# A change to a kernel

A Trainium2 kernel in Tile. Each change is traced through the code before it is run; then its result is given, and at the end why.

## The inputs

From the reference program:

~~~python
kernel_name = 'mk_gnn_ffn_d1_gnn_r8_7d8d88'
~~~

The reference program's inputs, by name, type and shape:

~~~text
x: float32 [1250, 512]
src: int32 [40000]
dst: int32 [40000]
L0_gnn_W1: float32 [512, 16]
L0_gnn_b1: float32 [16]
L0_gnn_W2: float32 [16, 512]
L0_gnn_b2: float32 [512]
L0_ffn_Wr: float32 [512, 8]
L0_ffn_br: float32 [8]
L0_ffn_W1: float32 [8, 512, 256]
L0_ffn_b1: float32 [8, 256]
L0_ffn_W2: float32 [8, 256, 512]
L0_ffn_b2: float32 [8, 512]
~~~

## The kernel

This version passes the check below.

~~~python
from contextlib import ExitStack
import concourse.bass as bass
import concourse.tile as tile
from concourse import mybir
from concourse.masks import make_identity
from concourse._compat import with_exitstack
F32 = mybir.dt.float32
F32R = mybir.dt.float32r
BF16 = mybir.dt.bfloat16
F16 = mybir.dt.float16
I32 = mybir.dt.int32
AF = mybir.ActivationFunctionType
ALU = mybir.AluOpType
AX = mybir.AxisListType
PSUM = bass.MemoryType.PSUM
DRAM = bass.MemoryType.DRAM
P = 125
NT = 10
N = P * NT
NCH = 320
BLOCKS = [(0, 128, 8), (128, 128, 12), (256, 64, 4)]
SPANS = [(0, 64, 6, 8), (64, 128, 8, 6), (128, 192, 10, 4), (192, 256, 12, 4), (256, 320, 4, 8)]
G = 16
ROFF = [0, 8, 20]
NREL = 24
PADL = 6
BW = 636
D = 512
KD = D // 128
F = 16
NE = 8
H = 256
EPS = 1e-5
LNC = [(0, 500), (500, 1000), (1000, 1250)]
C_R, C_W, C_M = F, F + NE, F + NE + F + 1
NA = C_M + 1
NS = 17
NS0 = 14
KZ = 65
KB = 32 + NE
NX = NA - C_R
DX = D + 2
NW = D + NX
@with_exitstack
def gnn_ffn_kernel(
    ctx: ExitStack,
    tc: tile.TileContext,
    x: bass.AP,
    xT: bass.AP,
    src: bass.AP,
    dst: bass.AP,
    g_w1: bass.AP,
    g_b1: bass.AP,
    g_w2: bass.AP,
    g_b2: bass.AP,
    f_wr: bass.AP,
    f_br: bass.AP,
    f_w1: bass.AP,
    f_b1: bass.AP,
    f_w2: bass.AP,
    f_b2: bass.AP,
    out: bass.AP,
):
    nc = tc.nc
    V = nc.vector
    A = nc.scalar
    MM = nc.tensor.matmul
    ctx.enter_context(tc.manual_schedule())
    ctx.enter_context(nc.allow_low_precision(reason="whole numbers, exact in their types"))
    const = ctx.enter_context(tc.tile_pool(name="const", bufs=1))
    dram = ctx.enter_context(tc.tile_pool(name="dram", bufs=1, space=DRAM))
    res = ctx.enter_context(tc.tile_pool(name="res", bufs=1))
    ps = ctx.enter_context(tc.tile_pool(name="ps", bufs=1, space=PSUM))
    rp = ctx.enter_context(tc.tile_pool(name="rp", bufs=1))
    build = ExitStack()
    Cp = build.enter_context(tc.tile_pool(name="Cp", bufs=1, side="right"))
    wk = build.enter_context(tc.tile_pool(name="wk", bufs=1, side="right"))
    edges = ExitStack()
    ed = edges.enter_context(tc.tile_pool(name="ed", bufs=1, side="right"))
    first = ExitStack()
    xp = first.enter_context(tc.tile_pool(name="xp", bufs=1))
    wtile = const.tile([128, 512], BF16, name="wtile")
    V.memset(wtile, 0.0)
    act0 = const.tile([128, 1], F32, name="act0")
    V.memset(act0, 1.0)
    A.activation(act0, act0, AF.Sqrt)
    def keep_warm(dest, n):
        for _ in range(n):
            MM(dest, wtile[:, :128], wtile[:, :dest.shape[1]], start=True, stop=True)
    pwarm = ps.tile([128, 512], F32, name="pwarm", tag="A", bufs=3)
    keep_warm(pwarm, 11)
    idx = {}
    for name, a in (("src", src), ("dst", dst)):
        idx[name] = const.tile([128, 3, P], I32, name=f"idx_{name}")
        nc.sync.dma_start(idx[name][:, 0:2, :],
                          a[64 * P:].rearrange("(b q p) -> q b p", b=2, p=P))
        nc.sync.dma_start(idx[name][:, 2, :], a[:128 * P].rearrange("(q p) -> q p", p=P))
    wa = const.tile([128, KD, NA], F32, name="wa")
    w17 = xp.tile([F + 1, D], F32, name="w17", tag="junk")
    nc.sync.dma_start(w17[:F], g_w2)
    nc.sync.dma_start(w17[F:], g_b2[None, :])
    nc.sync.dma_start(wa[:, :, :F], g_w1.rearrange("(k p) f -> p k f", p=128))
    nc.sync.dma_start(wa[:, :, C_R:C_W], f_wr.rearrange("(k p) e -> p k e", p=128))
    xs = res.tile([P, NT, D], F32, name="xs")
    xTs = xp.tile([128, KD, N], F32, name="xTs")
    for name, T0, T1 in (("T", 0, 1), ("x", 0, 1), ("T", 1, 2), ("x", 1, 2), ("T", 2, 3), ("x", 2, 5)):
        if name == "x":
            for p0, p1 in ((0, 112), (112, P)):
                nc.sync.dma_start(
                    xs[p0:p1, 2 * T0:2 * T1, :].rearrange("p (T j) d -> p T (j d)", j=2),
                    x.rearrange("(T p j) d -> p T (j d)", j=2, p=P)[p0:p1, T0:T1])
        else:
            n0, n1 = LNC[T0]
            nc.sync.dma_start(xTs[:, :, n0:n1], xT[:, :, n0:n1])
    w1 = res.tile([128, NE, KD, H], F32, name="w1")
    for e in range(NE):
        nc.sync.dma_start(w1[:, e], f_w1[e].rearrange("(k p) h -> p k h", p=128))
    ident = const.tile([128, 128], F32, name="ident")
    make_identity(nc, ident)
    identb = const.tile([128, 128], BF16, name="identb")
    A.copy(identb, ident)
    iota16 = ed.tile([128, 128, G], BF16, name="iota16")
    nc.gpsimd.iota(iota16, pattern=[[1, 128], [0, G]], base=0, channel_multiplier=0,
                   allow_small_or_imprecise_dtypes=True)
    ones512 = ed.tile([128, 128], F32, name="ones512")
    nc.gpsimd.memset(ones512, 1.0 / D)
    nc.gpsimd.memset(wa[:, :, C_M:], 1.0 / D)
    lim = const.tile([128, 3], F32, name="lim")
    nc.gpsimd.memset(lim[:64, 1:2], 9.0)
    nc.gpsimd.memset(lim[64:, 1:2], 11.0)
    nc.gpsimd.memset(lim[:64, 0:1], 5.0)
    nc.gpsimd.memset(lim[64:, 0:1], 7.0)
    nc.gpsimd.memset(lim[:64, 2:3], 3.0)
    nc.gpsimd.memset(lim[64:, 2:3], 8192.0)
    one = const.tile([128, 1], F32, name="one")
    nc.gpsimd.memset(one, 1.0)
    eps = const.tile([128, 1], F32, name="eps")
    nc.gpsimd.memset(eps, EPS)
    onesb = const.tile([128, 128], BF16, name="onesb")
    nc.gpsimd.memset(onesb, 1.0)
    iota_x = ed.tile([128, BW], F16, name="iota_x")
    nc.gpsimd.iota(iota_x, pattern=[[1, BW]], base=-PADL, channel_multiplier=0,
                   allow_small_or_imprecise_dtypes=True)
    iota_row = const.tile([128, 128], F32, name="iota_row")
    nc.gpsimd.iota(iota_row, pattern=[[1, 128]], base=0, channel_multiplier=0,
                   allow_small_or_imprecise_dtypes=True)
    iota_p = const.tile([128, 1], F32, name="iota_p")
    nc.gpsimd.iota(iota_p, pattern=[[0, 1]], base=0, channel_multiplier=1,
                   allow_small_or_imprecise_dtypes=True)
    iota_pi = const.tile([128, 1], I32, name="iota_pi")
    nc.gpsimd.iota(iota_pi, pattern=[[0, 1]], base=0, channel_multiplier=1)
    ta = const.tile([P, NT], F32, name="ta")
    nc.gpsimd.iota(ta.rearrange("p (T j) -> p T j", j=2), pattern=[[250, 5], [1, 2]], base=1,
                   channel_multiplier=2, allow_small_or_imprecise_dtypes=True)
    iota_s = const.tile([P, NS, NT], F32, name="iota_s")
    nc.gpsimd.iota(iota_s, pattern=[[1, NS], [0, NT]], base=0, channel_multiplier=0,
                   allow_small_or_imprecise_dtypes=True)
    gb1 = const.tile([P, F], F32, name="gb1")
    br = const.tile([P, NE], F32, name="br")
    wraw = xp.tile([KZ, NW], F32, name="wraw")
    fbr = xp.tile([KB, H + D], F32, name="fbr")
    nc.gpsimd.memset(wraw[:, :D], 0.0)
    nc.gpsimd.memset(fbr, 0.0)
    def late_loads():
        nc.sync.dma_start(gb1, g_b1[None, :].to_broadcast([P, F]))
        nc.sync.dma_start(br, f_br[None, :].to_broadcast([P, NE]))
        for i in range(3):
            nc.sync.dma_start(wraw[16 * i:16 * i + 16, :D], g_w2)
        for i in (48, 64):
            nc.sync.dma_start(wraw[i:i + 1, :D], g_b2[None, :])
        for i in (0, 32):
            nc.sync.dma_start(fbr[i:i + NE, :H], f_b1)
            nc.sync.dma_start(fbr[i:i + NE, H:], f_b2)
    isb = rp.tile([KB, 1], F32, name="isb")
    isi = rp.tile([KB, 1], I32, name="isi")
    reset = rp.tile([P, NE, NT], BF16, name="reset")
    reset_e = rp.tile([P, NT, NE], BF16, name="reset_e")
    tri = rp.tile([P, 128], BF16, name="tri")
    ones9 = rp.tile([128, NE + 1], F32, name="ones9")
    nti = rp.tile([128, NE + 1], I32, name="nti")
    wst = rp.tile([KZ, NW], F32R, name="wst")
    fb = rp.tile([KB, H + D], F32R, name="fb")
    z = rp.tile([P, NT, KZ], F32, name="z")
    def small_constants():
        V.tensor_scalar(isi, iota_pi[:KB], 31, None, op0=ALU.bitwise_and)
        V.tensor_scalar(tri, iota_row[:P], iota_p[:P], -1.0, op0=ALU.is_le, op1=ALU.mult)
        V.tensor_copy(isb, isi)
        V.memset(reset, 1.0)
        V.memset(reset_e, 1.0)
        V.memset(ones9, 1.0)
        V.memset(nti, 0)
        V.memset(reset[:, :, 0:1], 0.0)
        V.memset(reset_e[:, :, 0:1], 0.0)
        V.memset(z[:, :, 48:KZ], 0.0)
        V.memset(z[:, :, 48:KZ:16], 1.0)
        V.memset(a2[:, :, F:], 1.0)
    def weights_router():
        pwT = ps.tile([128, KD, KZ], F32, name="pwT", tag="m", bufs=3)
        for k in range(KD):
            nc.tensor.transpose(pwT[:, k, :], wraw[:, k * 128:(k + 1) * 128], ident[:KZ, :KZ])
        wT = xp.tile([128, KD, KZ], F32, name="wT")
        A.copy(wT, pwT)
        pwr = ps.tile([KZ, NX], F32, name="pwr", tag="m", bufs=3)
        for k in range(KD):
            MM(pwr, wT[:, k, :], wa[:, k, C_R:], start=(k == 0), stop=(k == KD - 1))
        A.copy(wraw[:, D:], pwr)
    def weights_parts():
        for w, raw, r0, r1 in ((wst, wraw, 32, 49), (fb, fbr, 32, KB)):
            A.copy(w, raw)
            V.tensor_sub(w[r0:r1], raw[r0:r1], w[r0:r1].bitcast(F32))
    def split_index(pool, i, name):
        half = pool.tile([128, 3, P], I32, name=f"half_{name}", tag=f"t0{name}")
        V.tensor_scalar(half, i, 1, None, op0=ALU.arith_shift_right)
        q = pool.tile([128, 3, P], I32, name=f"q_{name}", tag=f"t1{name}")
        V.tensor_scalar(q, half, 8389.0, None, op0=ALU.mult)
        par = pool.tile([128, 3, P], I32, name=f"par_{name}")
        V.tensor_scalar(par, i, 1, None, op0=ALU.bitwise_and)
        V.tensor_scalar(q, q, 20, None, op0=ALU.arith_shift_right)
        return half, q, par
    def index_lo(pool, half, q, name):
        lo = pool.tile([128, 3, P], BF16, name=f"lo_{name}")
        V.scalar_tensor_tensor(lo, q, -float(P), half, op0=ALU.mult, op1=ALU.add)
        return lo
    def index_hi(pool, q, par, name):
        hi = pool.tile([128, 3, P], BF16, name=f"hi_{name}")
        V.scalar_tensor_tensor(hi, q, 2.0, par, op0=ALU.mult, op1=ALU.add)
        return hi
    def by_edge(pool, v, name, dt):
        p_ = ps.tile([P, NCH], v.dtype, name=f"pe_{name}", tag="m", bufs=3)
        for b in range(3):
            m0, n, _ = BLOCKS[b]
            nc.tensor.transpose(p_[:, m0:m0 + n], v[:n, b, :],
                                (identb if v.dtype == BF16 else ident)[:n, :n])
        v_ = pool.tile([P, NCH], dt, name=f"e_{name}")
        A.copy(v_, p_)
        return v_
    def bc(v, n=F):
        return v[:, :, None].to_broadcast([P, NT, n])
    phc = res.tile([P, NT, NA], F32, name="phc")
    ss = res.tile([P, NT], F32, name="ss")
    a2 = res.tile([P, NT, F + 1], F32, name="a2")
    x1 = res.tile([P, 2, NT], F32, name="x1")
    r1 = res.tile([P, 2, NT], F32, name="r1")
    sc = res.tile([P, NT], F32, name="sc")
    dinv = r1[:, 0]
    dinv2 = res.tile([P, NT], F32, name="dinv2")
    b1d = res.tile([P, NT, F], F32, name="b1d")
    C = [Cp.tile([128, 10 * W, n], BF16, name=f"C{b}") for b, (m0, n, W) in enumerate(BLOCKS)]
    B = [Cp.tile([n, BW], BF16, name=f"B{b}") for b, (m0, n, W) in enumerate(BLOCKS)]
    cnt = [Cp.tile([n, W // 2, 2], BF16, name=f"cnt{b}") for b, (m0, n, W) in enumerate(BLOCKS)]
    flag = wk.tile([1, 1], I32, name="flag")
    half, q, par = split_index(ed, idx["src"], "f")
    lo = index_lo(ed, half, q, "f")
    e_lo = by_edge(ed, lo, "lo", BF16)
    dmin = ed.tile([128, 3], I32, name="dmin")
    V.tensor_reduce(dmin, idx["dst"], axis=AX.X, op=ALU.min)
    dm2 = ed.tile([128, 3], I32, name="dm2")
    V.tensor_scalar(dm2, dmin, 1, None, op0=ALU.arith_shift_right)
    nd20 = ed.tile([128, 3], F32, name="nd20")
    V.tensor_scalar(nd20, dm2, -20.0, None, op0=ALU.mult)
    hi = index_hi(ed, q, par, "f")
    rel10 = ed.tile([128, 3, P], BF16, name="rel10")
    for b in range(3):
        A.activation(rel10[:, b], idx["dst"][:, b], AF.Identity, scale=10.0, bias=nd20[:, b:b + 1])
    small_constants()
    cb = ed.tile([128, 3, P], BF16, name="cb")
    V.tensor_add(cb, rel10, hi)
    pw = ps.tile([128, KD, F + 1], F32, name="pw", tag="m", bufs=3)
    for k in range(KD):
        nc.tensor.transpose(pw[:, k, :], w17[:, k * 128:(k + 1) * 128], ident[:F + 1, :F + 1])
    e_cb = by_edge(ed, cb, "cb", BF16)
    A.copy(wa[:, :, C_W:C_M], pw)
    pc = ps.tile([128, C_M], F32, name="pc", tag="m", bufs=3)
    for k in range(KD):
        MM(pc, ones512, wa[:, k, :C_M], start=(k == 0), stop=(k == KD - 1))
    olo = [ed.tile([P, 128, G], BF16, name=f"olo{i}") for i in range(2)]
    ocb = [ed.tile([P, 120, G], BF16, name=f"ocb{i}") for i in range(2)]
    for i in range(2):
        nc.gpsimd.memset(olo[i][:, P:, :], 0.0)
    nc.gpsimd.memset(C[0][:, 60:80, 0:64], 0.0)
    nc.gpsimd.memset(C[1][:, 100:120, 0:64], 0.0)
    late_loads()
    groups = []
    for m0, m1, W, nb in SPANS:
        b = [i for i, (a, n, _) in enumerate(BLOCKS) if a <= m0 < a + n][0]
        groups += [(g, W, nb, b) for g in range(m0, m1, G)]
    chains = []
    def step(n):
        for _ in range(n):
            while chains:
                c = chains.pop(0)
                try:
                    next(c)
                except StopIteration:
                    continue
                chains.insert(min(2, len(chains)), c)
                break
    def onehots(i, n):
        g, W, nb, b = groups[i]
        V.tensor_tensor(olo[i % 2][:, :P, :], e_lo[:, None, g:g + G].to_broadcast([P, P, G]),
                        iota16[:P, :P, :], op=ALU.is_equal)
        step(n)
        V.tensor_tensor(ocb[i % 2][:, :10 * W, :],
                        e_cb[:, None, g:g + G].to_broadcast([P, 10 * W, G]),
                        iota16[:P, :10 * W, :], op=ALU.is_equal)
        step(n)
    def counts(i, warm=0):
        g, W, nb, b = groups[i]
        for s in range(0, G, nb):
            n = min(nb, G - s)
            pb = ps.tile([128, n, 10 * W], F32, name=f"pb{g}_{s}", tag="A", bufs=3)
            if s == 0:
                keep_warm(pb.rearrange("p c n -> p (c n)"), warm)
            for c in range(n):
                MM(pb[:, c, :], olo[i % 2][:, :, s + c], ocb[i % 2][:, :10 * W, s + c],
                   start=True, stop=True)
            mo = g + s - BLOCKS[b][0]
            A.copy(C[b][:, :10 * W, mo:mo + n], pb.rearrange("p c n -> p n c"))
    xw = wk.tile([NA, N], F32, name="xw")
    phs = {}
    nx0 = ed.tile([P, NT], F32, name="nx0")
    for t in range(0, NT, 2):
        nc.gpsimd.tensor_scalar(nx0[:, t:t + 2], xs[:, t:t + 2, 0], -1.0, None, op0=ALU.mult)
    def ln_w1(i):
        c, k = divmod(i, KD)
        n0, n1 = LNC[c]
        if k == 0:
            phs[c] = ps.tile([NA, 512], F32, name=f"ph{c}", tag="ph")
        MM(phs[c][:, :n1 - n0], wa[:, k, :], xTs[:, k, n0:n1], start=(k == 0), stop=(k == KD - 1))
        if k == KD - 1:
            A.copy(xw[:, n0:n1], phs[c][:, :n1 - n0])
    def ln_turn():
        pt = ps.tile([P, NT, NA], F32, name="pt", tag="pa")
        for t in range(NT):
            nc.tensor.transpose(pt[:, t, :], xw[:, t * P:t * P + P], ident[:NA, :NA])
        A.copy(phc, pt)
    junk = xp.tile([P, D], F32, name="junk", tag="junk")
    def ln_square(t):
        A.activation(junk, xs[:, t, :], AF.Square, bias=nx0[:, t:t + 1], accum_out=ss[:, t:t + 1])
    dm2f = ed.tile([128, 3], F32, name="dm2f")
    def count_rel(b, pcnt):
        m0, n, W = BLOCKS[b]
        ohr = ed.tile([P, W, n], BF16, name=f"ohr{b}", tag=("t0f", "ohr", "t1f")[b])
        V.tensor_tensor(
            ohr[:, :W, :n].rearrange("p w (g i) -> p w g i", i=G),
            e_rel[:, m0:m0 + n].rearrange("p (g i) -> p g i", i=G)[:, None].to_broadcast(
                [P, W, n // G, G]),
            iota16[:P, 0:10 * W:10, None, :].to_broadcast([P, W, n // G, G]), op=ALU.is_equal)
        for r in range(W):
            c = ROFF[b] + r
            MM(pcnt[:n, c:c + 1], ohr[:, r, :n], onesb[:P, :1], start=True, stop=True)
        A.copy(cnt[b].rearrange("p r j -> p (r j)"), pcnt[:n, ROFF[b]:ROFF[b] + W])
        V.tensor_scalar(B[b], iota_x[:n], dm2f[:n, b:b + 1], None, op0=ALU.is_equal)
    def window_ops(t):
        for b, (m0, n, W) in enumerate(BLOCKS):
            for r in range(W // 2):
                o = PADL + P * t - r
                yield b, r, B[b][:n, o:o + 128]
    def degree(pdeg, t):
        ops = list(window_ops(t))
        for i, (b, r, lhsT) in enumerate(ops):
            MM(pdeg[:, t, :], lhsT, cnt[b][:, r, :], start=(i == 0), stop=(i == len(ops) - 1))
    h3 = [wk.tile([P, NT, 3, F], BF16, name=f"h3_{i}") for i in range(2)]
    hf = wk.tile([P, NT, F], F32, name="hf")
    rest = wk.tile([P, NT, F], F32, name="rest")
    pa = {}
    JOBS = [(0, 0, 4), (0, 4, 8), (1, 0, 4), (1, 4, 8), (1, 8, 12), (2, 0, 4)]
    def first_parts(pdeg):
        V.tensor_scalar(x1[:, 0], pdeg[:P].rearrange("p t j -> p (t j)"), 1.0, None, op0=ALU.add)
        yield V.tensor_add(dm, phc[:, :, C_M], nx0)
        yield V.tensor_mul(dm, dm, dm)
        yield V.scalar_tensor_tensor(ss, dm, -float(D), ss, op0=ALU.mult, op1=ALU.add)
        V.tensor_scalar(x1[:, 1], ss, 1.0 / D, EPS, op0=ALU.mult, op1=ALU.add)
        yield A.activation(r1, x1, AF.Sqrt)
        yield
        yield V.reciprocal(r1, r1)
        yield V.tensor_mul(sc, r1[:, 0], r1[:, 1])
        V.tensor_mul(h3[0][:, :, 0, :], phc[:, :, :F], bc(sc))
        yield V.tensor_mul(hf, phc[:, :, :F], bc(sc))
        yield V.tensor_sub(rest, hf, h3[0][:, :, 0, :])
        yield V.tensor_copy(h3[0][:, :, 1, :], rest)
        yield V.tensor_sub(h3[0][:, :, 2, :], rest, h3[0][:, :, 1, :])
        yield V.tensor_mul(dinv2, dinv, dinv)
        yield V.tensor_mul(b1d, gb1[:, None, :].to_broadcast([P, NT, F]), bc(dinv))
    def window_sums(layer, q):
        b, r0, r1 = JOBS[q]
        n = BLOCKS[b][1]
        py = ps.tile([128, 10, 3, F], F32, name=f"py{layer}_{q}", tag="m", bufs=3)
        for r in range(r0, r1):
            for h in range(NT):
                MM(py[:n, r - r0].rearrange("p c f -> p (c f)"), C[b][:P, r * 10 + h, :],
                   h3[layer][:, h].rearrange("p c f -> p (c f)"), start=(h == 0),
                   stop=(h == NT - 1))
        return py
    def window_parts(layer, q, py):
        b, r0, r1 = JOBS[q]
        n, nr = BLOCKS[b][1], r1 - r0
        y = wk.tile([128, 4, F], F32, name=f"y{layer}_{q}", tag="y", bufs=4)
        y3 = wk.tile([128, 4, 3, F], BF16, name=f"y3{layer}_{q}", tag="y3", bufs=4)
        yield V.tensor_reduce(y[:n, :nr], py[:n, :nr].rearrange("p r c f -> p r f c"), axis=AX.X,
                              op=ALU.add)
        yield V.tensor_copy(y3[:n, :nr, 0, :], y[:n, :nr])
        yield V.tensor_sub(y[:n, :nr], y[:n, :nr], y3[:n, :nr, 0, :])
        yield V.tensor_copy(y3[:n, :nr, 1, :], y[:n, :nr])
        yield V.tensor_sub(y3[:n, :nr, 2, :], y[:n, :nr], y3[:n, :nr, 1, :])
        combine(layer, q, y3)
    def combine(layer, q, y3):
        b, r0, r1 = JOBS[q]
        n = BLOCKS[b][1]
        if q == 0:
            pa[layer] = ps.tile([128, 5, 2, 3, F], F32, name=f"pa{layer}", tag="pa")
        for r in range(r0, r1, 2):
            for t in range(5):
                o = PADL + P * t - r // 2
                MM(pa[layer][:, t].rearrange("p j c f -> p (j c f)"), B[b][:n, o:o + 128],
                   y3[:n, r - r0:r - r0 + 2].rearrange("p j c f -> p (j c f)"),
                   start=(q == 0 and r == r0 and t == 0), stop=False, skip_group_check=True)
    def loops(layer):
        MM(pa[layer].rearrange("p t j c f -> p (t j c f)"), identb[:P],
           h3[layer].rearrange("p t c f -> p (t c f)"), start=False, stop=True,
           skip_group_check=True)
        V.tensor_reduce(hf, pa[layer][:P].rearrange("p t j c f -> p (t j) f c"), axis=AX.X,
                        op=ALU.add)
    dd = dram.tile([N, DX], F32, name="dd")
    dm = ed.tile([P, NT], F32, name="dm")
    wid = ed.tile([128, 3], F32, name="wid")
    dmax = ed.tile([128, 3], F32, name="dmax")
    for i in range(len(groups)):
        onehots(i, 1 if i < 14 else 3)
        if i == 0:
            V.tensor_sub(wa[:, :, :C_M], wa[:, :, :C_M],
                         pc[:, None, :].to_broadcast([128, KD, C_M]))
        counts(i)
        if 1 <= i <= 6:
            ln_w1(2 * i - 2)
            ln_w1(2 * i - 1)
        for t in {1: (0,), 2: (1, 2), 3: (3, 4)}.get(i, (i + 1,) if 3 < i <= 8 else ()):
            ln_square(t)
        if i == 1:
            V.tensor_copy(dm2f, dm2)
            V.tensor_reduce(dmax, idx["dst"], axis=AX.X, op=ALU.max)
        if i == 2:
            e_rel = by_edge(ed, rel10, "rel", BF16)
            V.scalar_tensor_tensor(wid, dm2, -2.0, dmax, op0=ALU.mult, op1=ALU.add)
            pcnt = ps.tile([128, NREL], F32, name="pcnt", tag="m", bufs=3)
        if i in (3, 4, 5):
            count_rel(i - 3, pcnt)
        if i == 3:
            V.tensor_tensor(wid, wid, lim, op=ALU.is_gt)
            pv = ps.tile([1, 3], F32, name="pv", tag="m", bufs=3)
            MM(pv, one, wid, start=True, stop=True)
        if i == 5:
            V.tensor_reduce(flag, pv, axis=AX.X, op=ALU.max)
        if i == 7:
            ln_turn()
        if i == 6:
            pdeg = ps.tile([128, 5, 2], F32, name="pdeg", tag="m", bufs=3)
            for t in range(5):
                degree(pdeg, t)
        if i == 8:
            chains.append(first_parts(pdeg))
        if i == 9:
            weights_router()
        if i == 10:
            weights_parts()
        if i == 12:
            first.close()
            wp = ctx.enter_context(tc.tile_pool(name="wp", bufs=1, reuse_waits="tile"))
            w2 = wp.tile([128, NE, 2, D], F32R, name="w2")
            for e in range(NE):
                nc.sync.dma_start(w2[:, e].bitcast(F32),
                                  f_w2[e].rearrange("(m p) o -> p m o", p=128))
            nc.sync.dma_start(dd[:, :D], x)
        if 14 <= i:
            chains.append(window_parts(0, i - 14, window_sums(0, i - 14)))
    step(99)
    loops(0)
    pwarm = ps.tile([128, 512], F32, name="pwarm1", tag="A", bufs=3)
    keep_warm(pwarm, 13)
    edges.close()
    hp = ctx.enter_context(tc.tile_pool(name="hp", bufs=1, reuse_waits="tile"))
    w2h = hp.tile([128, NE, 2, D], F32R, name="w2h")
    for e in range(0, NE, 2):
        A.activation(w2h[:, e:e + 2], w2[:, e:e + 2].bitcast(F32), AF.Copy, scale=-1.0)
        nc.gpsimd.dma_start(w2[:, e:e + 2].bitcast(F32), w2h[:, e:e + 2].bitcast(F32),
                            accum_op=ALU.add)
    V.tensor_mul(hf, hf, bc(dinv2))
    V.tensor_add(hf, hf, b1d)
    V.tensor_scalar(h3[1][:, :, 0, :], hf, 0.0, None, op0=ALU.max)
    V.scalar_tensor_tensor(rest, hf, 0.0, h3[1][:, :, 0, :], op0=ALU.max, op1=ALU.subtract)
    V.tensor_copy(h3[1][:, :, 1, :], rest)
    V.tensor_sub(h3[1][:, :, 2, :], rest, h3[1][:, :, 1, :])
    for q in range(6):
        chains.append(window_parts(1, q, window_sums(1, q)))
        step(4)
    step(99)
    loops(1)
    V.tensor_mul(a2[:, :, :F], hf, bc(dinv))
    pwarm = ps.tile([128, 512], F32, name="pwarm2", tag="A", bufs=3)
    keep_warm(pwarm, 4)
    def general_path():
        with ExitStack() as gs:
            ga = gs.enter_context(tc.tile_pool(name="ga", bufs=1))
            gw = gs.enter_context(tc.tile_pool(name="gw", bufs=2))
            eg = {}
            for name in ("src", "dst"):
                half, q, par = split_index(ga, idx[name], f"g{name}")
                lo = index_lo(ga, half, q, f"g{name}")
                hi = index_hi(ga, q, par, f"g{name}")
                eg[name] = (by_edge(ga, lo, f"glo{name}", F32),
                            by_edge(ga, hi, f"ghi{name}", F32))
            def onehots(name, m, dt):
                lo, hi = eg[name]
                o = gw.tile([P, P], dt, name=f"o{name}{m}", tag=f"o{name}{dt}")
                V.tensor_scalar(o, iota_row[:P, :P], lo[:, m:m + 1], None, op0=ALU.is_equal)
                oh = gw.tile([P, NT], dt, name=f"oh{name}{m}", tag=f"oh{name}{dt}")
                V.tensor_scalar(oh, iota_row[:P, :NT], hi[:, m:m + 1], None, op0=ALU.is_equal)
                return o, oh
            pdeg = ps.tile([P, NT], F32, name="gpdeg", tag="ph")
            for m in range(NCH):
                o, oh = onehots("dst", m, BF16)
                MM(pdeg, o, oh, start=(m == 0), stop=(m == NCH - 1))
            gd = ga.tile([P, NT], F32, name="gd")
            V.tensor_scalar(gd, pdeg, 1.0, None, op0=ALU.add)
            A.activation(gd, gd, AF.Sqrt)
            V.reciprocal(gd, gd)
            V.tensor_mul(sc, gd, r1[:, 1])
            hs = ga.tile([P, NT, F], F32, name="ghs")
            V.tensor_mul(hs, phc[:, :, :F], bc(sc))
            h3 = ga.tile([P, NT, 3, F], BF16, name="gh3")
            rest = ga.tile([P, NT, F], F32, name="grest")
            for layer in range(2):
                V.tensor_copy(h3[:, :, 0, :], hs)
                V.tensor_sub(rest, hs, h3[:, :, 0, :])
                V.tensor_copy(h3[:, :, 1, :], rest)
                V.tensor_sub(h3[:, :, 2, :], rest, h3[:, :, 1, :])
                acc = ps.tile([P, NT, F], F32, name=f"gacc{layer}", tag="pa")
                for m in range(NCH):
                    o, oh = onehots("src", m, BF16)
                    pT = ps.tile([P, P], BF16, name=f"pT{layer}_{m}", tag="m", bufs=3)
                    nc.tensor.transpose(pT, o, identb[:P, :P])
                    oT = gw.tile([P, P], BF16, name=f"oT{layer}_{m}", tag="oT")
                    A.copy(oT, pT)
                    pg = ps.tile([P, NT, 3 * F], F32, name=f"pg{layer}_{m}", tag="A", bufs=3)
                    MM(pg.rearrange("p t f -> p (t f)"), oT, h3.rearrange("p t c f -> p (t c f)"),
                       start=True, stop=True)
                    pick = gw.tile([P, NT, 3 * F], F32, name=f"pick{layer}_{m}", tag="pick", bufs=1)
                    V.tensor_mul(pick, pg, bc(oh, 3 * F))
                    msg = gw.tile([P, F], F32, name=f"msg{layer}_{m}", tag="msg")
                    V.tensor_reduce(msg, pick.rearrange("p t (c f) -> p f c t", c=3), axis=AX.XY,
                                    op=ALU.add)
                    od, odh = onehots("dst", m, F32)
                    put = gw.tile([P, NT, F], F32, name=f"put{layer}_{m}", tag="put")
                    V.tensor_mul(put, bc(odh), msg[:, None, :].to_broadcast([P, NT, F]))
                    MM(acc.rearrange("p t f -> p (t f)"), od, put.rearrange("p t f -> p (t f)"),
                       start=(m == 0), stop=(m == NCH - 1))
                V.tensor_add(hs, acc, hs)
                V.tensor_mul(hs, hs, bc(gd))
                if layer == 0:
                    V.tensor_add(hs, hs, gb1[:, None, :].to_broadcast([P, NT, F]))
                    V.scalar_tensor_tensor(hs, hs, 0.0, bc(gd), op0=ALU.max, op1=ALU.mult)
            V.tensor_copy(a2[:, :, :F], hs)
    general = nc.values_load(flag[0:1, 0:1], min_val=0, max_val=128)
    build.close()
    with tc.If(general > 0):
        general_path()
    rt = ctx.enter_context(tc.tile_pool(name="rt", bufs=1, reuse_waits="tile"))
    MASK = -4096
    fp = ctx.enter_context(tc.tile_pool(name="fp", bufs=2, reuse_waits="tile"))
    iota_r = rt.tile([P, 128, NT], BF16, name="iota_r")
    nc.gpsimd.iota(iota_r, pattern=[[1, 128], [0, NT]], base=0, channel_multiplier=0,
                   allow_small_or_imprecise_dtypes=True)
    pwarm = ps.tile([128, 512], F32, name="pwarm3", tag="A", bufs=3)
    keep_warm(pwarm, 5)
    V.tensor_scalar(
        z[:, :, :64].rearrange("p t (i f) -> p t i f", f=32)[:, :, :, :F].bitcast(I32),
        a2[:, :, None, :F].to_broadcast([P, NT, 2, F]).bitcast(I32), MASK, None,
        op0=ALU.bitwise_and)
    V.tensor_sub(z[:, :, F:32], a2[:, :, :F], z[:, :, :F])
    zT = rt.tile([KZ, NT, P], F32R, name="zT")
    pax = ps.tile([P, NT, NX], F32, name="pax", tag="pa")
    for t0 in range(0, NT, 4):
        n = min(4, NT - t0)
        pz = ps.tile([KZ, 4, P], F32, name=f"pzT{t0}", tag="m", bufs=3)
        for i in range(n):
            nc.tensor.transpose(pz[:, i, :], z[:, t0 + i, :], ident[:P, :P])
        (V.tensor_copy if t0 == 4 else A.copy)(zT[:, t0:t0 + n, :], pz[:, :n, :])
    def add_d(t, engine):
        po = ps.tile([P, D], F32, name=f"pz{t}", tag="A", bufs=3)
        MM(po, zT[:, t, :], wst[:, :D], start=True, stop=True)
        (A.copy if engine is A else V.tensor_copy)(xs[:, t, :], po)
        if t % 2:
            nc.gpsimd.dma_start(
                dd[125 * (t - 1):125 * (t + 1), :D].rearrange("(p j) d -> p j d", j=2),
                xs[:, t - 1:t + 1, :], accum_op=ALU.add)
    add_d(0, V)
    add_d(1, A)
    for t in range(NT):
        MM(pax[:, t, :], zT[:, t, :], wst[:, D:], start=True, stop=True)
    add_d(2, V)
    add_d(3, A)
    st = rt.tile([P, NT, 2], F32, name="st")
    qf = rt.tile([P, NT, F + 2], F32, name="qf")
    V.tensor_copy(qf[:, :, F + 1], ss)
    V.scalar_tensor_tensor(qf[:, :, :F + 1], phc[:, :, C_W:C_M], 2.0, pax[:, :, NE:NE + F + 1],
                           op0=ALU.mult, op1=ALU.add)
    lg = rt.tile([P, NT, NE], F32, name="lg")
    V.tensor_add(lg, pax[:, :, :NE], phc[:, :, C_R:C_W])
    V.tensor_mul(qf[:, :, :F + 1], qf[:, :, :F + 1], a2)
    V.tensor_add(st[:, :, 0], pax[:, :, NX - 1], phc[:, :, C_M])
    sd = rt.tile([P, NT], F32, name="sd")
    V.tensor_reduce(sd, qf, axis=AX.X, op=ALU.add)
    A.activation(sd, sd, AF.Sqrt, scale=1.0 / D, bias=eps[:P])
    add_d(4, A)
    V.reciprocal(st[:, :, 1], sd)
    for j in range(2):
        nc.sync.dma_start(dd[:, D:].rearrange("(T p j) d -> j p T d", p=P, j=2)[j],
                          st.rearrange("p (T j) d -> j p T d", j=2)[j])
    for t in range(5, NT):
        add_d(t, A)
    bs = rt.tile([P, NT, NE], F32, name="bs")
    V.tensor_mul(bs, br[:, None, :].to_broadcast([P, NT, NE]), bc(sd, NE))
    V.tensor_add(lg, lg, bs)
    best = rt.tile([P, NT], F32, name="best")
    V.tensor_reduce(best, lg, axis=AX.X, op=ALU.max)
    key = rt.tile([P, NT, NE], F32, name="key")
    V.tensor_tensor(key, lg, bc(best, NE), op=ALU.is_equal)
    seen = rt.tile([P, NT, NE], F32, name="seen")
    V.tensor_tensor_scan(seen.rearrange("p t e -> p (t e)"),
                         reset_e.rearrange("p t e -> p (t e)"),
                         key.rearrange("p t e -> p (t e)"), 0.0, op0=ALU.mult, op1=ALU.add)
    mask = rt.tile([P, NE, NT], BF16, name="mask")
    V.scalar_tensor_tensor(mask.rearrange("p e t -> p t e"), seen, 1.0, key, op0=ALU.is_equal,
                           op1=ALU.mult)
    run = rt.tile([P, NE, NT], BF16, name="run")
    V.tensor_tensor_scan(run.rearrange("p e t -> p (e t)"), reset.rearrange("p e t -> p (e t)"),
                         mask.rearrange("p e t -> p (e t)"), 0.0, op0=ALU.mult, op1=ALU.add)
    pn = ps.tile([128, NE], F32, name="pn", tag="m", bufs=3)
    MM(pn, onesb[:P], run[:, :, NT - 1], start=True, stop=True)
    prk = ps.tile([128, NE, NT], F32, name="prk", tag="m", bufs=3)
    MM(prk.rearrange("p e t -> p (e t)"), onesb[:P], run.rearrange("p e t -> p (e t)"),
       start=True, stop=False)
    MM(prk.rearrange("p e t -> p (e t)"), tri, mask.rearrange("p e t -> p (e t)"),
       start=False, stop=True)
    V.tensor_scalar(nti[:, 1:], pn, 63.5, 1.0 / 128, op0=ALU.add, op1=ALU.mult)
    base = rt.tile([128, NE + 1], F32, name="base")
    V.tensor_tensor_scan(base, ones9, nti, 0.0, op0=ALU.mult, op1=ALU.add)
    slot = rt.tile([P, NE, NT], F32, name="slot")
    V.scalar_tensor_tensor(slot, base[:P, :NE, None].to_broadcast([P, NE, NT]), 128.0, prk[:P],
                           op0=ALU.mult, op1=ALU.add)
    ge = rt.tile([128, NS, NE], F32, name="ge")
    V.tensor_tensor(ge, iota_row[:, :NS, None].to_broadcast([128, NS, NE]),
                    base[:, None, 1:].to_broadcast([128, NS, NE]), op=ALU.is_ge)
    V.tensor_mul(slot, slot, mask)
    ej = rt.tile([128, NS], F32, name="ej")
    V.tensor_reduce(ej, ge, axis=AX.X, op=ALU.add)
    sl = rt.tile([P, NT], F32, name="sl")
    V.tensor_reduce(sl, slot.rearrange("p e t -> p t e"), axis=AX.X, op=ALU.add)
    sli = rt.tile([P, NT], I32, name="sli")
    V.tensor_scalar(sli, sl, -63.5, 1.0 / 128, op0=ALU.add, op1=ALU.mult)
    slb = rt.tile([P, NT], BF16, name="slb")
    V.scalar_tensor_tensor(slb, sli, -128.0, sl, op0=ALU.mult, op1=ALU.add)
    oht = rt.tile([P, NS, NT], F32, name="oht")
    V.tensor_tensor(oht, sli[:, None, :].to_broadcast([P, NS, NT]), iota_s, op=ALU.is_equal)
    ohr = rt.tile([P, 128, NT], F16, name="ohr")
    V.tensor_tensor(ohr, slb[:, None, :].to_broadcast([P, 128, NT]), iota_r, op=ALU.is_equal)
    tv = rt.tile([P, NS, NT], F16, name="tv")
    V.tensor_mul(tv, oht, ta[:, None, :].to_broadcast([P, NS, NT]))
    ptk = ps.tile([128, NS], F32, name="ptk", tag="m", bufs=3)
    for t in range(NT):
        MM(ptk, ohr[:, :, t], tv[:, :, t], start=(t == 0), stop=(t == NT - 1))
    pwarm = ps.tile([128, 512], F32, name="pwarm4", tag="A", bufs=3)
    keep_warm(pwarm, 16)
    gix = rt.tile([128, NS], I32, name="gix")
    V.tensor_scalar(gix, ptk, -1.0, 0.0, op0=ALU.add, op1=ALU.max)
    V.tensor_scalar(ej, ej, float(NE - 1), None, op0=ALU.min)
    eji = rt.tile([1, NS + 3], I32, name="eji")
    V.tensor_copy(eji[:, :NS], ej[0:1])
    V.tensor_copy(eji[:, NS:NS + 1], base[0:1, NE:])
    bsel = rt.tile([KB, NS, 128], F32R, name="bsel")
    bs0 = rt.tile([KB, NS], F32, name="bs0")
    V.tensor_scalar(bs0, ej[:KB], isb, None, op0=ALU.is_equal)
    A.copy(bsel, bs0[:, :, None].to_broadcast([KB, NS, 128]))
    emp = rt.tile([128, NS], F32, name="emp")
    V.tensor_scalar(emp, ptk, 0.0, 8192.0, op0=ALU.is_equal, op1=ALU.mult)
    six = rt.tile([128, NS], I32, name="six")
    V.scalar_tensor_tensor(six, ptk, -1.0, emp, op0=ALU.add, op1=ALU.add)
    scatters = []
    S = {}
    def gather(j):
        S["xg", j] = fp.tile([128, DX], F32, name=f"xg{j}", tag="xg", bufs=6)
        nc.gpsimd.indirect_dma_start(
            out=S["xg", j], out_offset=None, in_=dd,
            in_offset=bass.IndirectOffsetOnAxis(ap=gix[:, j:j + 1], axis=0))
    def norm(j):
        xg = S["xg", j]
        S["xn", j] = fp.tile([128, D], F32, name=f"xn{j}", tag="xn", bufs=3)
        V.tensor_scalar(S["xn", j], xg[:, :D], xg[:, D:D + 1], xg[:, D + 1:], op0=ALU.subtract,
                        op1=ALU.mult)
    def turn_x(j):
        pt = ps.tile([128, KD, 128], F32, name=f"pt{j}", tag="A", bufs=3)
        for k in range(KD):
            nc.tensor.transpose(pt[:, k, :], S["xn", j][:, k * 128:(k + 1) * 128], ident)
        S["xnT", j] = fp.tile([128, KD, 128], F32, name=f"xnT{j}", tag="xnT")
        A.copy(S["xnT", j], pt)
    def layer1(j):
        S["e", j] = e = nc.tensor.value_load(eji[0:1, j:j + 1], min_val=0, max_val=NE - 1)
        p1 = ps.tile([128, H], F32, name=f"p1{j}", tag="m", bufs=3)
        MM(p1, bsel[:, j, :], fb[:, :H], start=True, stop=False)
        for k in range(KD):
            MM(p1, S["xnT", j][:, k, :], w1[:, bass.ds(e, 1), k, :], start=False,
               stop=(k == KD - 1))
        S["h", j] = fp.tile([128, H], F32, name=f"h{j}", tag="h")
        A.activation(S["h", j], p1, AF.Relu)
    def turn_h(j):
        p_ = ps.tile([128, 2, 128], F32, name=f"ph{j}", tag="m", bufs=3)
        for m in range(2):
            nc.tensor.transpose(p_[:, m, :], S["h", j][:, m * 128:(m + 1) * 128], ident)
        S["hT", j] = hT = fp.tile([128, 3, 2, 128], F32R, name=f"hT{j}", tag="hT")
        A.copy(hT[:, 0], p_)
        A.activation(hT[:, 1], p_, AF.Copy, scale=-1.0)
        V.tensor_sub(hT[:, 2], hT[:, 0].bitcast(F32), p_)
    def layer2(j):
        p2 = ps.tile([128, D], F32, name=f"p2{j}", tag="A", bufs=3)
        MM(p2, bsel[:, j, :], fb[:, H:], start=True, stop=False)
        hT = S["hT", j]
        for m in range(2):
            for i, w in ((0, w2), (1, w2h), (2, w2h)):
                MM(p2, hT[:, i, m, :], w[:, bass.ds(S["e", j], 1), m, :], start=False,
                   stop=(m == 1 and i == 2))
        ot = fp.tile([128, D], F32, name=f"ot{j}", tag="ot", bufs=3)
        V.tensor_add(ot, S["xg", j][:, :D], p2)
        s_ = nc.gpsimd.indirect_dma_start(
            out=out, out_offset=bass.IndirectOffsetOnAxis(ap=six[:, j:j + 1], axis=0),
            in_=ot, in_offset=None, bounds_check=N - 1, oob_is_err=False)
        for o in scatters:
            tc.declare_no_dep(s_.ins, o.ins, reason="rows of other tokens")
        scatters.append(s_)
    def ffn(j0, j1):
        def on(f, j):
            if j0 <= j < j1:
                f(j)
        for j in range(j0 - 4, j1):
            on(gather, j + 4)
            on(norm, j + 3)
            on(turn_x, j + 2)
            on(turn_h, j)
            on(layer1, j + 1)
            on(layer2, j)
    ffn(0, NS0)
    more = nc.values_load(eji[0:1, NS:NS + 1], min_val=0, max_val=NS)
    with tc.If(more > NS0):
        ffn(NS0, NS)
_INS = [
    "x", "xT", "src", "dst", "L0_gnn_W1", "L0_gnn_b1", "L0_gnn_W2", "L0_gnn_b2", "L0_ffn_Wr",
    "L0_ffn_br", "L0_ffn_W1", "L0_ffn_b1", "L0_ffn_W2", "L0_ffn_b2",
]
def kernel(**inputs):
    import numpy as np
    import concourse.bacc as bacc
    from concourse.bass_utils import run_bass_kernel_spmd
    nc = bacc.Bacc("TRN2", target_bir_lowering=False, num_devices=1)
    x = np.asarray(inputs["x"]).reshape(5, P, 2, KD, 128)
    inputs = dict(inputs, xT=x.transpose(4, 3, 0, 2, 1).reshape(128, KD, NT * P))
    arrays, args = {}, []
    for name in _INS:
        a = np.ascontiguousarray(inputs[name])
        arrays[f"in_{name}"] = a
        args.append(nc.dram_tensor(f"in_{name}", a.shape, mybir.dt.from_np(a.dtype),
                                   kind="ExternalInput").ap())
    out = nc.dram_tensor("out", (N, D), F32, kind="ExternalOutput").ap()
    with tile.TileContext(nc) as tc:
        gnn_ffn_kernel(tc, *args, out)
    r = run_bass_kernel_spmd(nc, [arrays], core_ids=[0])
    return r.results[0]["out"]
~~~

## The check

Each version is built for the chip and then run in the instruction-level simulator with its race detector on. The run must end, and the outputs must be finite and agree with the reference within bounds. A version can fail by a data race, a semaphore race, a deadlock, NaN or inf, wrong values, a read of memory that it has not written, or a refusal by the build. The simulator fills memory that was never written with NaN and refuses most reads of bytes that still belong to an earlier tile. Tile gives a tile its slot at its first write; tiles of one tag take their slots in the order in which the code first writes them, while other ready work may be reordered; a deadlock over slots is found when the kernel is built. The race detector takes semaphore waits and drains, with what follows from them, as order. Queue order serves between TensorE's matmuls and transposes, except in the row-tile case below; on another engine it does not order a compute instruction's write after an earlier compute instruction's read, whatever the distance. It also counts as data races, when nothing orders them, two engines on one PSUM bank and 32-partition quadrant, reads included; two matmuls from different row tiles of one tiling mode into one bank and quadrant; and two Pool instructions in which different Q7 cores both read or both write the same 16 partitions, the cores being counted from each operand's start partition. A wait on an engine's compute instruction covers its earlier compute instructions. Most reads of SBUF or PSUM bytes last written under another tensor's name are refused, padding included.

## Change 1, to the kernel above

~~~diff
--- before.py
+++ after.py
@@ -204,10 +204,12 @@
         for k in range(KD):
             MM(pwr, wT[:, k, :], wa[:, k, C_R:], start=(k == 0), stop=(k == KD - 1))
         A.copy(wraw[:, D:], pwr)
-    def weights_parts():
-        for w, raw, r0, r1 in ((wst, wraw, 32, 49), (fb, fbr, 32, KB)):
-            A.copy(w, raw)
-            V.tensor_sub(w[r0:r1], raw[r0:r1], w[r0:r1].bitcast(F32))
+    def weights_high():
+        A.copy(wst, wraw)
+        A.copy(fb, fbr)
+    def weights_low():
+        for w, raw, r1 in ((wst, wraw, 49), (fb, fbr, KB)):
+            V.tensor_sub(w[32:r1], raw[32:r1], w[32:r1].bitcast(F32))
     def split_index(pool, i, name):
         half = pool.tile([128, 3, P], I32, name=f"half_{name}", tag=f"t0{name}")
         V.tensor_scalar(half, i, 1, None, op0=ALU.arith_shift_right)
@@ -268,6 +270,7 @@
     pw = ps.tile([128, KD, F + 1], F32, name="pw", tag="m", bufs=3)
     for k in range(KD):
         nc.tensor.transpose(pw[:, k, :], w17[:, k * 128:(k + 1) * 128], ident[:F + 1, :F + 1])
+    keep_warm(pwarm, 10)
     e_cb = by_edge(ed, cb, "cb", BF16)
     A.copy(wa[:, :, C_W:C_M], pw)
     pc = ps.tile([128, C_M], F32, name="pc", tag="m", bufs=3)
@@ -425,12 +428,16 @@
     dm = ed.tile([P, NT], F32, name="dm")
     wid = ed.tile([128, 3], F32, name="wid")
     dmax = ed.tile([128, 3], F32, name="dmax")
+    e_rel = by_edge(ed, rel10, "rel", BF16)
+    sums = {}
     for i in range(len(groups)):
-        onehots(i, 1 if i < 14 else 3)
+        onehots(i, 1 if i < 15 else 3)
         if i == 0:
             V.tensor_sub(wa[:, :, :C_M], wa[:, :, :C_M],
                          pc[:, None, :].to_broadcast([128, KD, C_M]))
-        counts(i)
+        if i == 7:
+            ln_turn()
+        counts(i, 1 if 7 <= i else 0)
         if 1 <= i <= 6:
             ln_w1(2 * i - 2)
             ln_w1(2 * i - 1)
@@ -440,7 +447,6 @@
             V.tensor_copy(dm2f, dm2)
             V.tensor_reduce(dmax, idx["dst"], axis=AX.X, op=ALU.max)
         if i == 2:
-            e_rel = by_edge(ed, rel10, "rel", BF16)
             V.scalar_tensor_tensor(wid, dm2, -2.0, dmax, op0=ALU.mult, op1=ALU.add)
             pcnt = ps.tile([128, NREL], F32, name="pcnt", tag="m", bufs=3)
         if i in (3, 4, 5):
@@ -451,19 +457,18 @@
             MM(pv, one, wid, start=True, stop=True)
         if i == 5:
             V.tensor_reduce(flag, pv, axis=AX.X, op=ALU.max)
-        if i == 7:
-            ln_turn()
         if i == 6:
             pdeg = ps.tile([128, 5, 2], F32, name="pdeg", tag="m", bufs=3)
             for t in range(5):
                 degree(pdeg, t)
-        if i == 8:
+        if i == 7:
             chains.append(first_parts(pdeg))
         if i == 9:
             weights_router()
         if i == 10:
-            weights_parts()
+            weights_high()
         if i == 12:
+            weights_low()
             first.close()
             wp = ctx.enter_context(tc.tile_pool(name="wp", bufs=1, reuse_waits="tile"))
             w2 = wp.tile([128, NE, 2, D], F32R, name="w2")
@@ -471,8 +476,13 @@
                 nc.sync.dma_start(w2[:, e].bitcast(F32),
                                   f_w2[e].rearrange("(m p) o -> p m o", p=128))
             nc.sync.dma_start(dd[:, :D], x)
-        if 14 <= i:
-            chains.append(window_parts(0, i - 14, window_sums(0, i - 14)))
+        for q, py in sums.items():
+            chains.append(window_parts(0, q, py))
+        sums.clear()
+        q = {13: 0, 14: 1, 15: 2, 16: 3, 17: 4, 19: 5}.get(i)
+        if q is not None:
+            sums[q] = window_sums(0, q)
+    chains.append(window_parts(0, 5, sums[5]))
     step(99)
     loops(0)
     pwarm = ps.tile([128, 512], F32, name="pwarm1", tag="A", bufs=3)
~~~

### Trace

1. Hunks in order.
 - a. `weights_parts` splits into `weights_high` (ScalarE copies to `wst`, `fb`) and `weights_low` (VectorE subtractions, rows 32:49 and 32:40).
 - b. `keep_warm(pwarm, 10)`: ten more matmuls into `pwarm`, tag `A`.
 - c. `e_rel` is built before the loop: PSUM tile `pe_rel`, tag `m`; reads `rel10`.
 - d. `onehots` steps the chains once per call up to i=14, three times from i=15.
 - e. `ln_turn()` moves ahead of `counts(7)`: `xw`, `pt` (tag `pa`), `phc`.
 - f. `counts` gets one warm matmul into `pb` for i≥7.
 - g. `first_parts` is queued at i=7 instead of 8: `pdeg`, `ss`, `phc`, `h3[0]`.
 - h. `weights_high` at i=10, `weights_low` at i=12 before `first.close()`.
 - i. `window_sums` at i=13,14,15,16,17,19, its `window_parts` queued one trip later: `C[b]`, `py` (tag `m`), `pa`.

2. Groups. `SPANS` with G=16 gives 20 groups: i=0-3 (W=6), 4-7 (W=8) in block 0; 8-11 (W=10), 12-15 (W=12) in block 1; 16-19 (W=4) in block 2. So `C[0]` is complete after `counts(7)`, `C[1]` after `counts(15)`, `C[2]` after `counts(19)`.

3. Hunks a, h. Writers of `wraw`: memset, `late_loads`, and `A.copy(wraw[:, D:], pwr)` at i=9, all before `A.copy(wst, wraw)` at i=10. `weights_low` keeps the ranges: the old `r0` was 32 for both, `r1` 49 and KB=40. Both SBUF inputs start at partition 32. It runs once, after the copies, and nothing touches `wst` or `fb` between i=10 and 12. Are `wraw` and `fbr` read after their pool closes? `weights_low()` stands on the line above `first.close()`, so the reads are traced while `xp` is open. The `w2` DMAs may land on those bytes; `wp` is opened with `reuse_waits="tile"`, and the subtractions are accessors of `wraw` and `fbr`, whose release follows all accessors. The code behind `reuse_waits` is not printed. The local name `r1` shadows the tile `r1` only inside the function.

4. Hunk b. `pwarm` is still the only tile of tag `A`; the next, `pb0_0`, is first written in `counts(0)`. The ten matmuls read only `wtile`, set at the top, and use start and stop. Neighbours on TensorE are the transposes into `pw` and `pe_cb`, other live tiles and hence other banks. Nobody reads `pwarm`. Only delay is added.

5. Hunk c. `rel10` is written by three `A.activation` calls well above. Tag `m` order of first writes becomes `pe_lo`, `pw`, `pe_cb`, `pc`, `pe_rel`, with 3 slots. When `pe_rel` needs a slot, `pe_lo`, `pw` and `pe_cb` have had their ScalarE copies traced; only `pc` is held, until the `V.tensor_sub` at i=0. Two of three slots in use. `e_rel` is first read in `count_rel` at i=3. It already lived in `ed`, so the pool does not grow.

6. Hunk e. `ln_w1(2i-2)`, `ln_w1(2i-1)` for i=1..6 cover indices 0..11, chunks c=0..2; the last `A.copy(xw[:, 1000:1250], ...)` is at i=6. `ln_turn` at the top of i=7 finds all of `xw` written. `pt` is the first tile of tag `pa` and is released by `A.copy(phc, pt)`, long before `pa0`.

7. Hunk f. Does the warm matmul fit a bank and `wtile`? Width is n·10W: i=7, 6·80=480; i=8-11, 4·100=400; i=12-15, 4·120=480; i=16-19, 8·40=320. All are ≤512. It writes zeros over `pb`; each `MM(pb[:, c, :], ..., start=True, stop=True)` then overwrites its own columns. The Trainium skill, PSUM — Partial Sum Buffer, states that `first_mm` clears bits and not data, and that matmuls complete in program order, so earlier columns survive and the zeros land first. Contraction is 128 rows against 125, both from partition 0 with M=128: no second row tile. The warm matmul merely becomes the first write that takes the slot.

8. Hunks d, g. `first_parts` yields: 1 `dm` add (with the `pdeg` read), 2 `dm` square, 3 `ss` update, 4 Sqrt, 5 empty, 6 reciprocal, 7 `sc`, 8 `hf` (with `h3[0][:, :, 0]`), 9 `rest`, 10 part 1, 11 part 2, 12 `dinv2`, 13 `b1d`. It is queued at the end of i=7, and each trip up to 14 makes two steps: i=8 yields 1-2, i=9 3-4, i=10 5-6, i=11 7-8, i=12 9-10, i=13 11-12, i=14 yield 13 and the end.
 Is `ss` read before its last column is written? `ln_square` runs t=0 at i=1, 1-2 at i=2, 3-4 at i=3, then t=i+1 for i=4..8, so t=9 comes at i=8, after `onehots(8)`. The steps of `onehots(8)` touch `pdeg` (i=6), `phc` (i=7), `nx0` and `dm` only. `V.scalar_tensor_tensor(ss, dm, ...)` is yield 3, traced in `onehots(9)`, after `ln_square(9)`. The margin is one step, and it holds.

9. Hunk i, inputs. `window_sums(0, 0)` at the end of i=13 reads all three parts of `h3[0]`; part 2 is yield 11, traced in `onehots(13)` earlier in that trip. `JOBS` 0 and 1 read `C[0]` (done at 7). Job 2 reads `C[1]` at the end of i=15, after `counts(15)` in the same trip; jobs 3 and 4 follow at 16 and 17. Job 5 reads `C[2]` at the end of i=19, after `counts(19)`. The columns that W=6 and W=10 leave out are covered by the two unchanged memsets.

10. Hunk i, chains. `window_parts` has five yields, and the sixth `next` runs `combine`. From i=15 a trip makes six steps.
 - End of 13: `py0` written. End of 14: chain 0 queued, `py1` written.
 - i=15: chain 0 runs whole, `combine(0,0)`; chain 1 queued, `py2`.
 - i=16: chain 1; `py3`. i=17: chain 2; `py4`. i=18: chain 3; chain 4 queued, `q` is None.
 - i=19: chain 4; `sums` is empty, then `sums[5]` is set. After the loop chain 5 is queued, `step(99)` drains it, `loops(0)` follows.
 Each job is queued once, and job 0 combines first, so the one `start=True` into `pa0` (q=0, r=0, t=0) precedes all accumulation. `b1d` and `dinv2` are written by i=14.

11. Slots of tag `m` in the loop. `pcnt` and `pv` (i=3) are released at i=5, `pdeg` (i=6) at i=8, `pwT` and `pwr` within i=9. When `py(q)` is first written, the reduce of `py(q-2)` has already been traced in that trip's `onehots`, and only `py(q-1)` is held: two of three. Is there a cycle through TensorE? `combine(0,0)` waits on VectorE's `y3`, which waits on `py0`, issued two trips earlier on TensorE. Every wait points back in program order. Tags `y`, `y3` with 4 slots hold one chain at a time.

12. Names. The loop rebinds `q`, formerly the tile from `split_index`; its last use is `index_hi(ed, q, par, "f")` above the loop, and the helpers take `q` as a parameter. No explicit semaphore is added or removed.

13. Weighing. No fault was met. The riskiest new access is the read of `ss` by the earlier `first_parts`, closed by `onehots(i, 1 ...)` giving only two steps at i=8, which leaves yield 3 behind `ln_square(9)`. Next are `h3[0]` at i=13, closed by yield 11, and the `w2` DMAs over the `xp` bytes just read, which rest on `reuse_waits="tile"`. The version is expected to pass.

Verdict before the run: it passes the check (chance of passing: 88 in 100).

### Result

The version passed the check.

## Why change 1 passed

A near version read memory that it had not written, or went out of bounds:

~~~text
RuntimeError: Attempt to read data for sbuf tensor h3_0_299 (id: 81) accessed memory that's partially uninitialized
~~~

From that version to this one:

~~~diff
--- before.py
+++ after.py
@@ -462,5 +462,5 @@
             for t in range(5):
                 degree(pdeg, t)
-        if i == 8:
+        if i == 7:
             chains.append(first_parts(pdeg))
         if i == 9:
~~~

The change moves the first `window_sums(0, q)` up to the end of i=13. Its matmuls read all three parts of `h3[layer][:, h]`, and part 2 is written only by the eleventh yield of `first_parts`, `V.tensor_sub(h3[0][:, :, 2, :], rest, h3[0][:, :, 1, :])`.

The deciding rule comes from the code. A generator's instruction is traced only when `step` reaches it, and `onehots` calls `step(n)` twice, with n=1 for i<15. A read traced before its writer finds no write to wait for.

With `if i == 7:` the chain runs yields 1-2 at i=8, 3-4 at 9, 5-6 at 10, 7-8 at 11, 9-10 at 12 and 11-12 at 13. Part 2 is written in `onehots(13)`, ahead of `window_sums(0, 0)`.

With `if i == 8:` everything slips one trip: i=13 ends at yield 10, and part 2 is first written in `onehots(14)`. Parts 0 and 1 exist, part 2 does not, which matches "partially uninitialized" for `h3_0_299`. The message names no instruction; the reader is likely a matmul into `py` of job 0.

The kernel before change 1 also queued the chain at i=8, but its sums began at i=14, after six steps of `onehots(14)` had passed yield 11.

Queuing earlier is bounded too: the `ss` update, yield 3, must follow `ln_square(9)` at i=8 (earlier queuing not run).

On a chip. No chip run of this version is shown, and a pass in the simulator leaves that open.

The trace in hindsight. Steps 8 and 9 decided it: the yield count puts part 2 of `h3[0]` in `onehots(13)`, before `window_sums(0, 0)`. Step 13 ranked this read behind `ss`; it is the one the near version broke.

Step 1d, "steps the chains once per call ... three times": `onehots` calls `step(n)` twice, so two and six steps, as steps 8 and 10 use.

Step 11, "traced in that trip's `onehots`, and only `py(q-1)` is held": false for q=5. Job 3's reduce is traced at i=18 and job 4's in `onehots(19)`, so no earlier `py` is held.

Step 8, "touch `pdeg` (i=6), `phc` (i=7), `nx0` and `dm` only": the first of those steps also writes `x1[:, 0]`. Neither step touches `ss`, so the conclusion stands.

Step 3 rested on the unprinted `reuse_waits`. The pass settles the `w2` loads after `first.close()` for the simulator only.

To carry over. When a change moves a consumer earlier in a loop that drains generators by a step count, number the yields and count the steps per trip. Confirm that the write of every part of the tile is traced before its first read.
